# A change to a kernel

A Trainium2 kernel in Tile. Each change is traced through the code before it is run; then its result is given, and at the end why.

## The inputs

From the reference program:

~~~python
kernel_name = 'mk_decoder_postln_d2_seqx_r4_32e19d'
~~~

The reference program's inputs, by name, type and shape:

~~~text
x: float32 [32, 100, 256]
ctx_1024: float32 [32, 361, 256]
fside_BxSxS2_0: float32 [32, 100, 361]
L0_attn_w_qkv: float32 [768, 256]
L0_attn_b_qkv: float32 [768]
L0_attn_w_o: float32 [256, 256]
L0_attn_b_o: float32 [256]
L0_xattn_Wq: float32 [256, 256]
L0_xattn_bq: float32 [256]
L0_xattn_Wk: float32 [256, 256]
L0_xattn_bk: float32 [256]
L0_xattn_Wv: float32 [256, 256]
L0_xattn_bv: float32 [256]
L0_xattn_Wo: float32 [256, 256]
L0_xattn_bo: float32 [256]
L0_xattn_distance_scaling: float32 []
L0_ffn_weight: float32 [256, 256]
L0_ffn_ln_gamma: float32 [256]
L0_ffn_ln_beta: float32 [256]
L1_attn_Wq: float32 [16, 16]
L1_attn_Wk: float32 [16, 16]
L1_attn_Wv: float32 [16, 16]
L1_attn_W_out: float32 [256, 256]
L1_attn_b_out: float32 [256]
L1_xattn_Wq: float32 [256, 256]
L1_xattn_bq: float32 [256]
L1_xattn_Wk: float32 [256, 256]
L1_xattn_bk: float32 [256]
L1_xattn_Wv: float32 [256, 256]
L1_xattn_bv: float32 [256]
L1_xattn_Wo: float32 [256, 256]
L1_xattn_bo: float32 [256]
L1_ffn_Wg: float32 [256, 8]
L1_ffn_bg: float32 [8]
L1_ffn_W1: float32 [8, 256, 256]
L1_ffn_b1: float32 [8, 256]
L1_ffn_W2: float32 [8, 256, 256]
L1_ffn_b2: float32 [8, 256]
~~~

## The kernel

This version passes the check below.

~~~python
from contextlib import ExitStack
import numpy as np
import concourse.bass as bass
import concourse.tile as tile
from concourse import bass_isa, mybir
from concourse.masks import make_identity
from concourse._compat import with_exitstack
F32 = mybir.dt.float32
I32 = mybir.dt.int32
AF = mybir.ActivationFunctionType
ALU = mybir.AluOpType
AX = mybir.AxisListType
B, S, D, H, DH = 32, 100, 256, 16, 16
SK = 361
E = 8
P = 128
NC2 = D // P
NG = 4
KCH = [(0, 120), (120, 120), (240, 122)]
SLOTS = 5
GROUP = 4
ROW = D + 2
WROW = 2 * NC2 * D + NC2
PER_EXPERT = B * S // P
BLOCKS = PER_EXPERT + E - 1
BLOCKS_AT_MOST = E * PER_EXPERT + E - 1
FILLS = 23
NO_TOKEN = 1.0e6
LAYER = (0, SLOTS * B + 20)
LOWEST = -3.4028235e38
QB = 128.0
FFN_EPS = 1e-05
def head(g, j):
    return 8 * (g // 2) + 2 * j + g % 2
class Step:
    def __init__(self, scores, turn, sums):
        self.scores, self.turn, self.sums = scores, turn, sums
@with_exitstack
def decoder_kernel(ctx: ExitStack, tc: tile.TileContext, a: dict, out: bass.AP):
    nc = tc.nc
    const = ctx.enter_context(tc.tile_pool(name="const", bufs=1))
    state = ctx.enter_context(tc.tile_pool(name="state", bufs=1))
    x_all = state.tile([S, B, ROW], F32, name="x_all")
    xs = [x_all[:, b, :D] for b in range(B)]
    xnT = state.tile([P, NC2, B, S], F32, name="xnT")
    absmax = state.tile([P, B], F32, name="absmax")
    regions = tc.dram_tile([BLOCKS_AT_MOST * P, ROW], F32, name="regions")
    table = state.tile([P, 2, BLOCKS], I32, name="table")
    mhalf = const.tile([P, 1], F32, name="mhalf")
    nc.gpsimd.memset(mhalf, -0.5)
    def layer_norm_scale(pool, src, eps, kind, tag):
        n = src.shape[0]
        st = pool.tile([n, 6], F32, tag="ln_st", name=f"st_{tag}")
        nc.vector.bn_stats(st, src)
        mv = pool.tile([n, 2], F32, tag=f"ln_mv_{kind}", name=f"mv_{tag}")
        nc.vector.bn_aggr(mv, st)
        rs = pool.tile([n, 1], F32, tag=f"ln_rs_{kind}", name=f"rs_{tag}")
        nc.gpsimd.tensor_scalar_add(rs, mv[:, 1:2], eps)
        nc.gpsimd.tensor_tensor(rs, rs, mhalf[:n], ALU.pow)
        return mv[:, 0:1], rs
    def centre_and_scale(dst, src, scale):
        nc.vector.tensor_scalar(dst, src, scale[0], scale[1], ALU.subtract, ALU.mult)
    with ExitStack() as att:
        w1 = att.enter_context(tc.tile_pool(name="w1", bufs=1))
        w2 = att.enter_context(tc.tile_pool(name="w2", bufs=2))
        sm = att.enter_context(tc.tile_pool(name="sm", bufs=4))
        ps_s = att.enter_context(tc.tile_pool(name="ps_s", bufs=1, space=bass.MemoryType.PSUM))
        ps_r = att.enter_context(tc.tile_pool(name="ps_r", bufs=4, space=bass.MemoryType.PSUM))
        att.enter_context(tc.manual_schedule())
        def bank(tag):
            return ps_r.tile([P, 512], F32, tag="r", name=f"r_{tag}")
        def split(t, n):
            return t.rearrange("p (n s) -> p n s", n=n)
        nc.scalar.preload_act_table_set("natural_log_exp_and_others")
        ident = const.tile([P, P], F32, name="ident")
        make_identity(nc, ident)
        tiny = const.tile([P, 1], F32, name="tiny")
        nc.gpsimd.memset(tiny, 1e-09)
        nc.gpsimd.memset(absmax, 0.0)
        ids = const.tile([S, B], I32, name="ids")
        nc.gpsimd.iota(ids, [[S, B]], base=0, channel_multiplier=1)
        nc.vector.tensor_copy(x_all[:, :, D + 1], ids)
        no_token = const.tile([P, ROW], F32, name="no_token")
        nc.gpsimd.memset(no_token, 0.0)
        nc.gpsimd.memset(no_token[:, D + 1:], NO_TOKEN)
        c = {}
        def load(*names, eng=None):
            for n in names:
                c[n] = const.tile(list(a[n].shape), F32, name=f"c_{n}")
                (eng or nc.sync).dma_start(c[n], a[n])
        def load_row(*names, eng=None):
            for n in names:
                w = a[n].shape[1]
                c[n] = const.tile([P, w], F32, name=f"c_{n}")
                (eng or nc.sync).dma_start(c[n], a[n].to_broadcast([P, w]))
        nc.sync.dma_start(xs[0], a["x"][0])
        load("l0s_wq", "l0s_wk")
        load("parity", "l0s_bq", "l0s_bk", "l0s_bv", "l0x_bq", "l0x_bk", "l0x_bv", "l1x_bq", "l1x_bk", "l1x_bv",
             eng=nc.scalar)
        load("l0s_wv")
        load("l0s_wo", "l0x_wk", eng=nc.scalar)
        for b in range(1, 4):
            nc.sync.dma_start(xs[b], a["x"][b])
        load_row("l0s_bo", "dscale", "l0x_bo")
        load("l0x_wv", "l0x_wq")
        load("l0x_wo", "ffn_w", eng=nc.scalar)
        load_row("ffn_g", "ffn_b")
        def load_late():
            load("l1s_wq", "l1s_wk", "l1s_wv", "l1s_wo", "l1x_wq", "l1x_wk", "l1x_wv", "l1x_wo", "wg")
            load_row("l1s_bo", "l1x_bo", "bg", "rank", "base", "order")
            load("below")
        ndist = const.tile([P, 1], F32, name="ndist")
        nc.vector.tensor_scalar(ndist, c["dscale"], -1.0, None, ALU.mult)
        nc.vector.tensor_tensor(ndist, ndist, c["dscale"], ALU.min)
        def masked(scale, bias, name):
            sc = const.tile([P, 2], F32, name=f"{name}_scale")
            nc.vector.tensor_scalar(sc, c["parity"], scale, None, ALU.mult)
            if bias is None:
                return sc, None
            bs = const.tile([P, 2, NC2], F32, name=f"{name}_bias")
            for p in range(2):
                nc.vector.tensor_scalar(bs[:, p, :], bias, sc[:, p:p + 1], None, ALU.mult)
            return sc, bs
        qm = {("s", 0): masked(1.0 / 16.0, c["l0s_bq"], "qm_s0"), ("x", 0): masked(0.25, c["l0x_bq"], "qm_x0"),
              ("s", 1): masked(1.0 / 16.0, None, "qm_s1"), ("x", 1): masked(0.25, c["l1x_bq"], "qm_x1")}
        def fold_value_bias(n):
            wide = w1.tile([P, NC2, P], F32, tag="fold", name=f"fold_{n}")
            nc.vector.tensor_copy(wide, c[n + "_bv"].unsqueeze(2).to_broadcast([P, NC2, P]))
            ps = bank(f"fold_{n}")[:, :D]
            for k in range(NC2):
                nc.tensor.matmul(ps, lhsT=wide[:, k, :], rhs=c[n + "_wo"][:, k, :], start=(k == 0), stop=(k == NC2 - 1))
            nc.vector.tensor_tensor(c[n + "_bo"], ps, c[n + "_bo"], ALU.add)
        def pair(shape, name):
            return [w1.tile(shape, F32, name=f"{name}_{i}") for i in range(2)]
        v_self = pair([P, H, 32], "v_self")
        v_cross = pair([P, len(KCH), H, 32], "v_cross")
        pr_cross = pair([S, NG, SK + 1], "pr")
        for t in v_self:
            nc.gpsimd.memset(t[:, :, DH:], 1.0)
        for t in v_cross:
            nc.gpsimd.memset(t[:, :, :, DH:], 1.0)
        for t in pr_cross:
            nc.gpsimd.memset(t[:, :, SK:], 0.0)
        zero = const.tile([S, SK], F32, name="zero")
        nc.gpsimd.memset(zero, 0.0)
        def next_tile(tiles):
            tiles.append(tiles.pop(0))
            return tiles[-1]
        live = {}
        def transpose_rows(src, kind, tag, dst=None):
            ps = bank(f"x_{kind}{tag}")[:, :NC2 * S]
            for k in range(NC2):
                nc.tensor.transpose(ps[:, k * S:(k + 1) * S], src[:, k * P:(k + 1) * P], ident[:S, :S])
            if dst is None:
                dst = w2.tile([P, NC2, S], F32, tag=f"xT_{kind}", name=f"xT_{kind}{tag}")
            nc.scalar.copy(dst, split(ps, NC2))
            return dst
        def project(ps, w, srcT):
            for m in range(NC2):
                if len(w.shape) == 2:
                    nc.tensor.matmul(ps[:, m, :], lhsT=w, rhs=srcT[:, m, :], start=True, stop=True)
                    continue
                for k in range(NC2):
                    nc.tensor.matmul(ps[:, m, :], lhsT=w[:, k, m * P:(m + 1) * P], rhs=srcT[:, k, :],
                                     start=(k == 0), stop=(k == NC2 - 1))
        def mask_queries(ps, kind, l, tag):
            scale, bias = qm[kind, l]
            qz = w2.tile([P, 2, NC2, S], F32, tag=f"qz_{kind}", name=f"qz_{kind}_{tag}")
            for p in range(2):
                if bias is None:
                    nc.scalar.activation(qz[:, p], ps, AF.Identity, scale=scale[:, p:p + 1])
                else:
                    nc.vector.scalar_tensor_tensor(qz[:, p], ps, scale[:, p:p + 1],
                                                   bias[:, p, :].unsqueeze(2).to_broadcast([P, NC2, S]),
                                                   ALU.mult, ALU.add)
            return qz
        def score(dst, qz, kT, g, j):
            k, p = divmod(g, 2)
            rows = slice(32 * j, 32 * j + 32)
            nc.tensor.matmul(dst, lhsT=qz[rows, p, k, :], rhs=kT[rows, k, :], start=True, stop=True)
        def score_banks(tag):
            return ps_s.tile([P, NG, 512], F32, tag="s", name=f"sc_{tag}")
        def normalised(avs, tag):
            psn = bank(f"n_{tag}")[:S].rearrange("p (h r) -> p h r", r=32)
            for g in range(NG):
                nc.tensor.transpose(psn[:, g * NG:(g + 1) * NG, :].rearrange("p h r -> p (h r)"), avs[:, g, :], ident)
            rc = sm.tile([S, H], F32, tag="rc", name=f"rc_{tag}")
            nc.vector.reciprocal(rc, psn[:, :, DH])
            o = w2.tile([S, H, DH], F32, tag="o", name=f"o_{tag}")
            nc.vector.tensor_tensor(o, psn[:, :, :DH], rc.unsqueeze(2).to_broadcast([S, H, DH]), ALU.mult)
            return o
        def add_share(share, kind, b, tag):
            y = w2.tile([S, D], F32, tag=f"y_{kind}", name=f"y_{kind}{tag}")
            nc.gpsimd.tensor_tensor(y, xs[b], share[:S], ALU.add)
            return y
        def residual(oT, w_o, y, weight, kind, tag):
            pso = bank(f"o_{kind}{tag}")[:S, :D]
            for k in range(NC2):
                nc.tensor.matmul(pso, lhsT=oT[:, k, :], rhs=w_o[:, k, :], start=(k == 0), stop=(k == NC2 - 1))
            nc.vector.scalar_tensor_tensor(y, y, weight, pso, ALU.mult, ALU.add)
            return layer_norm_scale(sm, y, 1e-05, kind, f"{kind}{tag}")
        def self_step(l, b):
            t, tag = live[l, b], f"s{l}_{b}"
            def scores():
                sc = score_banks(tag)
                sg = sc[:S, :, :NG * S].rearrange("p j (g k) -> p j g k", k=S)
                for g in range(NG):
                    for j in range(NG):
                        score(sg[:, j, g, :], t["qz_s"], t["kT_s"], g, j)
                pr = w1.tile([S, NG, NG, S], F32, tag="prs", name=f"pr_{tag}")
                mx = sm.tile([S, NG, NG], F32, tag="mx", name=f"mx_{tag}")
                nc.vector.tensor_reduce(mx, sg, AX.X, ALU.max)
                def centre():
                    nc.vector.tensor_tensor(pr, sg, mx.unsqueeze(3).to_broadcast([S, NG, NG, S]), ALU.subtract)
                t["pr_s"] = pr
                return [centre]
            def turn(i):
                if i == 0:
                    t["pT_s"] = w1.tile([S, NG, NG, S], F32, tag="pTs", name=f"pT_{tag}")
                for g in ((0, 1), (2,), (3,))[i]:
                    pt = split(bank(f"t_{tag}_{g}")[:S, :NG * S], NG)
                    for j in range(NG):
                        nc.tensor.transpose(pt[:, j, :], t["pr_s"][:, j, g, :], ident[:S, :S])
                    nc.scalar.activation(t["pT_s"][:, g], pt, AF.Exp)
            def sums():
                av = split(bank(f"a_{tag}")[:, :NG * S], NG)
                for g in range(NG):
                    for j in range(NG):
                        nc.tensor.matmul(av[32 * j:32 * j + 32, g, :], lhsT=t["v_s"][:S, head(g, j), :],
                                         rhs=t["pT_s"][:, g, j, :], start=True, stop=True)
                t["av_s"] = w2.tile([P, NG, S], F32, tag="avs_s", name=f"avs_{tag}")
                nc.scalar.copy(t["av_s"], av)
            return Step(scores, turn, sums)
        def cross_step(l, b, g):
            t, tag = live[l, b], f"x{l}_{b}_{g}"
            def scores():
                sc = score_banks(tag)[:S, :, :SK]
                for j in range(NG):
                    score(sc[:, j, :], t["qz_x"], t["kT_x"], g, j)
                pr = t["pr_x", g] = next_tile(pr_cross)
                bias = zero if l else t["bias"]
                def centre(j):
                    def do():
                        mx = sm.tile([S, 1], F32, tag="mxx", name=f"mx_{tag}_{j}")
                        nc.vector.tensor_tensor_reduce(pr[:, j, :SK], sc[:, j, :], bias, 1.0, LOWEST, ALU.add, ALU.max, mx)
                        nc.gpsimd.tensor_tensor(pr[:, j, :SK], pr[:, j, :SK], mx.to_broadcast([S, SK]), ALU.subtract)
                    return do
                return [centre(j) for j in range(NG)]
            def turn(i):
                k0, n = KCH[i]
                if i == 0:
                    t["pT_x", g] = w2.tile([P, len(KCH), NG, S], F32, tag="pT", name=f"pT_{tag}")
                pt = split(bank(f"t_{tag}_{i}")[:, :NG * S], NG)
                for j in range(NG):
                    nc.tensor.transpose(pt[:n, j, :], t["pr_x", g][:, j, k0:k0 + n], ident[:S, :S])
                nc.scalar.activation(t["pT_x", g][:n, i], pt[:n], AF.Exp)
            def sums():
                if g == 0:
                    t["av_x"] = w2.tile([P, NG, S], F32, tag="avs_x", name=f"avs_{tag}")
                av = bank(f"a_{tag}")[:, :S]
                for i, (k0, n) in enumerate(KCH):
                    n = min(n, SK - k0)
                    for j in range(NG):
                        nc.tensor.matmul(av[32 * j:32 * j + 32, :], lhsT=t["v_x"][:n, i, head(g, j), :],
                                         rhs=t["pT_x", g][:n, i, j, :], start=(i == 0), stop=(i == len(KCH) - 1))
                nc.scalar.copy(t["av_x"][:, g, :], av)
            return Step(scores, turn, sums)
        plan, steps = {}, {}
        def at(slot, place, do):
            plan.setdefault((slot, place), []).append(do)
        def plan_batch(l, b):
            start = LAYER[l] + SLOTS * b
            early = LAYER[l] + (2 * b - 8 if b < 4 else SLOTS * (b - 4) + 2)
            t = live[l, b] = {}
            pre, sx = ("l0s", "l0x") if l == 0 else ("l1s", "l1x")
            tag = f"{l}_{b}"
            def keep(key, f):
                def do():
                    t[key] = f()
                return do
            def load_ctx():
                ct = w2.tile([P, NC2, SK], F32, tag="ctx", name=f"ctx_{tag}")
                nc.sync.dma_start(ct, a["ctxT"][b])
                return ct
            def load_dist():
                d = w2.tile([S, SK], F32, tag="dist", name=f"dist_{tag}")
                nc.sync.dma_start(d, a["dist"][b])
                return d
            def distance_bias():
                nc.scalar.activation(t["bias"], t["bias"], AF.Ln, bias=tiny[:S])
                nc.scalar.activation(t["bias"], t["bias"], AF.Identity, scale=ndist[:S])
            def clipped():
                xq = w2.tile([P, NC2, S], F32, tag="xq", name=f"xq_{b}")
                nc.vector.tensor_scalar(xq, xnT[:, :, b, :], xscale, QB - FFN_EPS, ALU.mult, ALU.min)
                nc.vector.tensor_scalar(xq, xq, -QB + FFN_EPS, None, ALU.max)
                return xq
            def feed_forward():
                psf = bank(f"f_{b}")[:S, :D]
                for k in range(NC2):
                    nc.tensor.matmul(psf, lhsT=t["xq"][:, k, :], rhs=wq[:, k, :], start=(k == 0), stop=(k == NC2 - 1))
                y = t["y_f"] = w2.tile([S, D], F32, tag="y_f", name=f"y_f{b}")
                nc.vector.scalar_tensor_tensor(y, psf, yscale[:S], xs[b], ALU.mult, ALU.add)
                return layer_norm_scale(sm, y, 1e-05, "f", f"f_{b}")
            def self_queries():
                t["qk"] = split(bank(f"qk_{tag}")[:, :4 * S], 4)
                project(t["qk"][:, :2, :], c[pre + "_wq"], t["xT"])
                t["qz_s"] = mask_queries(t["qk"][:, :2, :], "s", l, tag)
            def self_keys():
                ps = t["qk"][:, 2:, :]
                project(ps, c[pre + "_wk"], t["xT"])
                kT = t["kT_s"] = w2.tile([P, NC2, S], F32, tag="kT_s", name=f"kT_s{tag}")
                if l:
                    nc.scalar.copy(kT, ps)
                else:
                    for m in range(NC2):
                        nc.scalar.activation(kT[:, m, :], ps[:, m, :], AF.Identity, bias=c["l0s_bk"][:, m:m + 1])
            def self_values():
                w = c[pre + "_wv"]
                ps = bank(f"v_{tag}")[:S, :D]
                for k in range(NC2):
                    if len(w.shape) == 2:
                        nc.tensor.matmul(ps[:, k * P:(k + 1) * P], lhsT=t["xT"][:, k, :], rhs=w, start=True, stop=True)
                    else:
                        nc.tensor.matmul(ps, lhsT=t["xT"][:, k, :], rhs=w[:, k, :], start=(k == 0), stop=(k == NC2 - 1))
                v = next_tile(v_self)
                nc.scalar.copy(v[:S, :, :DH], ps.rearrange("p (h d) -> p h d", d=DH))
                return v
            def cross_queries():
                ps = split(bank(f"q_{tag}")[:, :NC2 * S], NC2)
                project(ps, c[sx + "_wq"], t["x2T"])
                return mask_queries(ps, "x", l, tag)
            def cross_keys(m):
                if m == 0:
                    t["kT_x"] = w2.tile([P, NC2, SK], F32, tag="kT_x", name=f"kT_x{tag}")
                ps = bank(f"k_{tag}_{m}")[:, :SK]
                for k in range(NC2):
                    nc.tensor.matmul(ps, lhsT=c[sx + "_wk"][:, k, m * P:(m + 1) * P], rhs=t["ctx"][:, k, :],
                                     start=(k == 0), stop=(k == NC2 - 1))
                nc.scalar.activation(t["kT_x"][:, m, :], ps, AF.Identity, bias=c[sx + "_bk"][:, m:m + 1])
            def cross_values(i):
                k0, n = KCH[i]
                n = min(n, SK - k0)
                if i == 0:
                    t["v_x"] = next_tile(v_cross)
                if i != 1:
                    t["psv"] = bank(f"v_{tag}_{i}")
                ps = t["psv"][:n, (i % 2) * D:(i % 2 + 1) * D]
                for k in range(NC2):
                    nc.tensor.matmul(ps, lhsT=t["ctx"][:, k, k0:k0 + n], rhs=c[sx + "_wv"][:, k, :],
                                     start=(k == 0), stop=(k == NC2 - 1))
                if i == 1:
                    nc.scalar.copy(t["v_x"][:n, 0:2, :, :DH],
                                   t["psv"][:n].rearrange("p (i h d) -> p i h d", i=2, d=DH))
                elif i == 2:
                    nc.scalar.copy(t["v_x"][:n, 2, :, :DH], ps.rearrange("p (h d) -> p h d", d=DH))
            def feed_forward_input():
                xn = t["xn"] = w2.tile([S, D], F32, tag="xn", name=f"xn_{b}")
                mean, rs = t["ln_n"]
                nc.vector.scalar_tensor_tensor(xn, xs[b], mean, c["ffn_g"][:S], ALU.subtract, ALU.mult)
                nc.vector.scalar_tensor_tensor(xn, xn, rs, c["ffn_b"][:S], ALU.mult, ALU.add)
                nc.vector.tensor_reduce(absmax[:S, b:b + 1], xn, AX.X, ALU.max, apply_absolute_value=True)
            def router():
                first, n = group_of(b)
                if b == first:
                    routed["logits"] = w2.tile([S, GROUP, E], F32, tag="logits", name=f"logits_{b}")
                ps = bank(f"l_{b}")[:S, :E]
                for k in range(NC2):
                    nc.tensor.matmul(ps, lhsT=t["x3T"][:, k, :], rhs=c["wg"][:, k, :], start=(k == 0), stop=(k == NC2 - 1))
                nc.vector.tensor_tensor(routed["logits"][:, b - first, :], ps, c["bg"][:S], ALU.add)
            def flat(o):
                return o.rearrange("p h d -> p (h d)")
            kv = start - 5
            if l and b < 2:
                kv = LAYER[l] - 18 + 2 * b
            at(kv - 5 if kv == start - 5 else kv - 2, 0, keep("ctx", load_ctx))
            if l == 0:
                if b > 3:
                    at(early - 10, 0, lambda: nc.sync.dma_start(xs[b], a["x"][b]))
                at(start - 7, 0, keep("bias", load_dist))
                at(start - 4, 3, distance_bias)
            else:
                at(early - 7, 2, keep("xq", clipped))
                at(early - 6, 1, keep("ln_f", feed_forward))
                at(early - 5, 1, lambda: centre_and_scale(xs[b], t["y_f"], t["ln_f"]))
            at(early - 4, 0, keep("xT", lambda: transpose_rows(xs[b], "s", tag)))
            at(early - 3, 0, self_queries)
            at(early - 3, 1, self_keys)
            at(early - 2, 1, keep("v_s", self_values))
            steps[early] = self_step(l, b)
            at(early, 0, keep("y_s", lambda: add_share(c[pre + "_bo"], "s", b, tag)))
            at(early + 1, 0, keep("o_s", lambda: normalised(t["av_s"], f"s{tag}")))
            at(early + 1, 3, keep("oT_s", lambda: transpose_rows(flat(t["o_s"]), "os", tag)))
            at(early + 2, 2, keep("ln_s", lambda: residual(t["oT_s"], c[pre + "_wo"], t["y_s"], 1.0 if l else 2.0, "s", tag)))
            at(early + 3, 2, lambda: centre_and_scale(xs[b], t["y_s"], t["ln_s"]))
            at(start - 4, 0, keep("x2T", lambda: transpose_rows(xs[b], "x", tag)))
            at(start - 4, 2, keep("qz_x", cross_queries))
            at(kv, 2, lambda: cross_keys(0))
            at(kv + 1, 1, lambda: cross_keys(1))
            at(kv + 2, 2, lambda: cross_values(0))
            at(kv + 2, 3, lambda: cross_values(1))
            at(kv + 3, 1, lambda: cross_values(2))
            for g in range(NG):
                steps[start + (0, 1, 3, 4)[g]] = cross_step(l, b, g)
            at(start + 5, 0, keep("y_x", lambda: add_share(c[sx + "_bo"], "x", b, tag)))
            at(start + 5, 2, keep("o_x", lambda: normalised(t["av_x"], f"x{tag}")))
            at(start + 6, 0, keep("oT_x", lambda: transpose_rows(flat(t["o_x"]), "ox", tag)))
            at(start + 7, 1, keep("ln_x", lambda: residual(t["oT_x"], c[sx + "_wo"], t["y_x"], 1.0, "x", tag)))
            at(start + 8, 1, lambda: centre_and_scale(xs[b], t["y_x"], t["ln_x"]))
            if l == 0:
                at(start + 8, 2, keep("ln_n", lambda: layer_norm_scale(sm, xs[b], 0.001, "n", f"n_{b}")))
                at(start + 9, 3, feed_forward_input)
                at(start + 11, 3, lambda: transpose_rows(t["xn"], "n", tag, dst=xnT[:, :, b, :]))
            else:
                at(start + 9, 0, keep("x3T", lambda: transpose_rows(xs[b], "m", tag)))
                at(start + 10, 1, router)
                first, n = group_of(b)
                if b == first + n - 1:
                    at(start + 10, 3, lambda: probabilities(first, n))
                    at(start + 11, 3, lambda: places(first, n))
                    for i in range(n):
                        at(start + 12 + i, 1, lambda i=i: send(first + i))
        routed = {}
        ones = const.tile([S, P], F32, name="ones")
        nc.gpsimd.memset(ones, 1.0)
        sofar = const.tile([S, E], F32, name="sofar")
        nc.gpsimd.memset(sofar, 0.0)
        row = const.tile([S, B], F32, name="row")
        place = const.tile([S, B], I32, name="place")
        def group_of(b):
            if b == B - 1:
                return b, 1
            first = b // GROUP * GROUP
            return first, min(GROUP, B - 1 - first)
        def over_experts(t):
            return t.unsqueeze(2).to_broadcast([S, t.shape[1], E])
        def probabilities(first, n):
            lg = routed["logits"][:, :n, :]
            col = sm.tile([S, GROUP], F32, tag="col", name=f"col_{first}")[:, :n]
            nc.vector.tensor_reduce(col, lg, AX.X, ALU.max)
            nc.vector.tensor_tensor(lg, lg, over_experts(col), ALU.subtract)
            nc.scalar.activation(lg, lg, AF.Exp)
            nc.vector.tensor_reduce(col, lg, AX.X, ALU.add)
            nc.vector.reciprocal(col, col)
            nc.vector.tensor_tensor(lg, lg, over_experts(col), ALU.mult)
            top = x_all[:, first:first + n, D]
            nc.vector.tensor_reduce(top, lg, AX.X, ALU.max)
            hot = routed["hot"] = w2.tile([S, GROUP, E], F32, tag="hot", name=f"hot_{first}")[:, :n, :]
            nc.vector.tensor_tensor(hot, lg, over_experts(top), ALU.is_equal)
            nc.vector.tensor_tensor(hot, hot, c["rank"][:S].unsqueeze(1).to_broadcast([S, n, E]), ALU.mult)
            nc.vector.tensor_reduce(col, hot, AX.X, ALU.max)
            nc.vector.tensor_tensor(hot, hot, over_experts(col), ALU.is_equal)
        def places(first, n):
            hot = routed["hot"]
            ahead = w2.tile([S, GROUP, E], F32, tag="ahead", name=f"ahead_{first}")[:, :n, :]
            for i in range(n):
                nc.vector.tensor_copy(ahead[:, i, :], sofar)
                nc.vector.tensor_tensor(sofar, sofar, hot[:, i, :], ALU.add)
            ps = bank(f"p_{first}")[:S, :n * E]
            for k, (w, v) in enumerate(((c["below"], hot), (ones[:, :S], ahead))):
                nc.tensor.matmul(ps, lhsT=w, rhs=v.rearrange("p g e -> p (g e)"), start=(k == 0), stop=(k == 1))
            ps = ps.rearrange("p (g e) -> p g e", e=E)
            nc.vector.tensor_tensor(ahead, ps, c["base"][:S].unsqueeze(1).to_broadcast([S, n, E]), ALU.add)
            nc.vector.tensor_tensor(ahead, ahead, hot, ALU.mult)
            nc.vector.tensor_reduce(row[:, first:first + n], ahead, AX.X, ALU.add)
        def scatter(group, **kw):
            i = nc.gpsimd.indirect_dma_start(in_offset=None, **kw).ins
            tc.declare_no_dep(i, group=group, reason="every token has a row of its own")
            tc.add_to_no_dep_group(group, i)
        def send(b):
            nc.gpsimd.tensor_copy(place[:, b:b + 1], row[:, b:b + 1])
            scatter("regions", out=regions, out_offset=bass.IndirectOffsetOnAxis(ap=place[:, b:b + 1], axis=0),
                    in_=x_all[:, b, :])
        def fill(i):
            n = BLOCKS_AT_MOST // FILLS
            nc.sync.dma_start(regions[i * n * P:(i + 1) * n * P].rearrange("(p r) w -> p r w", p=P),
                              no_token.unsqueeze(1).to_broadcast([P, n, ROW]))
        def block_table():
            ps = bank("counts")[:, :E]
            nc.tensor.matmul(ps, lhsT=ones, rhs=sofar, start=True, stop=True)
            full = w1.tile([P, E, B], F32, tag="full", name="full")
            nc.vector.tensor_tensor(full[:, :, :PER_EXPERT], ps.unsqueeze(2).to_broadcast([P, E, PER_EXPERT]),
                                    c["order"][:, :PER_EXPERT].unsqueeze(1).to_broadcast([P, E, PER_EXPERT]), ALU.is_gt)
            n = sm.tile([P, E], F32, tag="tb_n", name="tb_n")
            nc.vector.tensor_reduce(n, full[:, :, :PER_EXPERT], AX.X, ALU.add)
            upto = sm.tile([P, E], F32, tag="tb_upto", name="tb_upto")
            nc.vector.tensor_copy(upto[:, 0:1], n[:, 0:1])
            for e in range(1, E):
                nc.vector.tensor_tensor(upto[:, e:e + 1], upto[:, e - 1:e], n[:, e:e + 1], ALU.add)
            nc.vector.tensor_scalar(upto, upto, float(P), None, ALU.mult)
            nc.vector.tensor_scalar(n, n, -float(P), float(B * S), ALU.mult, ALU.add)
            past = w1.tile([P, BLOCKS, E], F32, tag="past", name="past")
            nc.vector.tensor_tensor(past, c["order"].unsqueeze(2).to_broadcast([P, BLOCKS, E]),
                                    upto.unsqueeze(1).to_broadcast([P, BLOCKS, E]), ALU.is_ge)
            col = sm.tile([P, BLOCKS], F32, tag="tb_col", name="tb_col")
            nc.vector.tensor_reduce(col, past, AX.X, ALU.add)
            nc.vector.tensor_scalar(table[:, 1, :], col, float(E - 1), None, ALU.min)
            nc.vector.tensor_tensor(past, past, n.unsqueeze(1).to_broadcast([P, BLOCKS, E]), ALU.mult)
            nc.vector.tensor_reduce(col, past, AX.X, ALU.add)
            nc.vector.tensor_tensor(table[:, 0, :], col, c["order"], ALU.add)
        def run_slots():
            slots = [s for s, _ in plan]
            for s in range(min(slots), max(slots) + 1):
                def side(place):
                    for do in plan.get((s, place), ()):
                        do()
                ahead, nxt, now = (steps.get(s + d) for d in (2, 1, 0))
                centre = ahead.scores() if ahead else []
                for do in centre[:2]:
                    do()
                side(0)
                for do in centre[2:]:
                    do()
                for i in range(3):
                    if nxt:
                        nxt.turn(i)
                    if i < 2:
                        side(i + 1)
                if now:
                    now.sums()
                side(3)
        small = {n: const.tile([P, k], F32, name=n) for n, k in (("wq", NC2 * D), ("beta", 1), ("thr", 2), ("asum", 1),
                                                                ("gmax", 1), ("gamma", 1), ("xscale", 1), ("yscale", 1))}
        wq = small["wq"].rearrange("p (k d) -> p k d", k=NC2)
        beta, thr, asum, gmax, gamma, xscale, yscale = (small[n] for n in ("beta", "thr", "asum", "gmax", "gamma",
                                                                           "xscale", "yscale"))
        def round_weights():
            nc.vector.tensor_reduce(asum, c["ffn_w"], AX.XY, ALU.add, apply_absolute_value=True)
            nc.gpsimd.partition_all_reduce(beta, asum, P, bass_isa.ReduceOp.add)
            nc.vector.tensor_scalar(beta, beta, 1.0 / (D * D), None, ALU.mult)
            nc.vector.tensor_scalar(thr[:, 0:1], beta, FFN_EPS, 0.5, ALU.add, ALU.mult)
            nc.vector.tensor_scalar(thr[:, 1:2], thr[:, 0:1], -1.0, None, ALU.mult)
            nc.vector.tensor_scalar(wq, c["ffn_w"], thr[:, 1:2], None, ALU.is_lt)
            nc.vector.scalar_tensor_tensor(wq, c["ffn_w"], thr[:, 0:1], wq, ALU.is_gt, ALU.subtract)
        def scale_of_all():
            nc.vector.tensor_reduce(gmax, absmax, AX.X, ALU.max)
            nc.gpsimd.partition_all_reduce(gamma, gmax, P, bass_isa.ReduceOp.max)
            nc.vector.reciprocal(xscale, gamma)
            nc.vector.tensor_scalar(xscale, xscale, QB, None, ALU.mult)
            nc.vector.tensor_scalar(yscale, gamma, beta, 1.0 / QB, ALU.mult, ALU.mult)
        fold_value_bias("l0s")
        nc.vector.tensor_scalar(c["l0s_bo"], c["l0s_bo"], 0.5, None, ALU.mult)
        fold_value_bias("l0x")
        for l in range(2):
            for b in range(B):
                plan_batch(l, b)
        at(2, 0, load_late)
        for i in range(FILLS):
            at(SLOTS * (i + 5), 3, lambda i=i: fill(i))
        at(14, 3, round_weights)
        at(18, 3, lambda: fold_value_bias("l1x"))
        at(SLOTS * B + 4, 3, scale_of_all)
        run_slots()
        block_table()
    with ExitStack() as moe:
        mw = moe.enter_context(tc.tile_pool(name="mw", bufs=1))
        m2 = moe.enter_context(tc.tile_pool(name="m2", bufs=2))
        m4 = moe.enter_context(tc.tile_pool(name="m4", bufs=4))
        ps_m = moe.enter_context(tc.tile_pool(name="ps_m", bufs=2, space=bass.MemoryType.PSUM))
        moe.enter_context(tc.manual_schedule())
        b2 = mw.tile([P, E, D], F32, name="b2")
        nc.sync.dma_start(b2, a["b2"].to_broadcast([P, E * D]).rearrange("p (e d) -> p e d", e=E))
        y_all = mw.tile([P, BLOCKS, D], F32, name="y_all")
        to_all = mw.tile([P, BLOCKS], I32, name="to_all")
        blocks = [{} for _ in range(BLOCKS)]
        def load_block(i):
            t = blocks[i]
            first = nc.values_load(table[0:1, 0, i:i + 1], engines=(mybir.EngineType.SP,), min_val=0,
                                   max_val=(BLOCKS_AT_MOST - 1) * P)
            t["e"] = nc.values_load(table[0:1, 1, i:i + 1], engines=(mybir.EngineType.SP, mybir.EngineType.DVE),
                                    min_val=0, max_val=E - 1)
            t["x"] = m4.tile([P, ROW], F32, tag="xb", name=f"xb_{i}")
            nc.sync.dma_start(t["x"], regions[bass.ds(first, P), :])
            t["w"] = m4.tile([P, WROW], F32, tag="wb", name=f"wb_{i}")
            nc.sync.dma_start(t["w"], a["experts"][bass.ds(t["e"], 1)].rearrange("o p n -> (o p) n"))
        def turn_block(i):
            t = blocks[i]
            ps = ps_m.tile([P, NC2, P], F32, tag="t", name=f"bt_{i}")
            for k in range(NC2):
                nc.tensor.transpose(ps[:, k, :], t["x"][:, k * P:(k + 1) * P], ident)
            t["xT"] = m2.tile([P, NC2, P], F32, tag="bxT", name=f"bxT_{i}")
            nc.scalar.copy(t["xT"], ps)
        def first_layer(i):
            t = blocks[i]
            ps = ps_m.tile([P, NC2, P], F32, tag="h", name=f"bh_{i}")
            t["hT"] = m2.tile([P, NC2, P], F32, tag="bhT", name=f"bhT_{i}")
            for m in range(NC2):
                for k in range(NC2):
                    nc.tensor.matmul(ps[:, m, :], lhsT=t["w"][:, k * D + m * P:k * D + (m + 1) * P], rhs=t["xT"][:, k, :],
                                     start=(k == 0), stop=(k == NC2 - 1))
            for m in range(NC2):
                nc.scalar.activation(t["hT"][:, m, :], ps[:, m, :], AF.Gelu, bias=t["w"][:, 2 * NC2 * D + m:2 * NC2 * D + m + 1])
        def second_layer(i):
            t = blocks[i]
            ps = ps_m.tile([P, D], F32, tag="o", name=f"bo_{i}")
            for m in range(NC2):
                nc.tensor.matmul(ps, lhsT=t["hT"][:, m, :], rhs=t["w"][:, (NC2 + m) * D:(NC2 + m + 1) * D],
                                 start=(m == 0), stop=(m == NC2 - 1))
            nc.vector.tensor_copy(to_all[:, i:i + 1], t["x"][:, D + 1:])
            y = t["y"] = y_all[:, i, :]
            nc.vector.tensor_tensor(y, ps, b2[:, bass.ds(t["e"], 1), :].rearrange("p o d -> p (o d)"), ALU.add)
            nc.vector.scalar_tensor_tensor(y, y, t["x"][:, D:D + 1], t["x"][:, :D], ALU.mult, ALU.add)
            t["ln"] = layer_norm_scale(m4, y, 1e-05, "b", f"b_{i}")
        def store_block(i):
            t = blocks[i]
            centre_and_scale(t["y"], t["y"], t["ln"])
            scatter("out", out=out.rearrange("b s d -> (b s) d"),
                    out_offset=bass.IndirectOffsetOnAxis(ap=to_all[:, i:i + 1], axis=0), in_=t["y"],
                    bounds_check=B * S - 1, oob_is_err=False)
        for i in range(-3, BLOCKS + 1):
            for f, d in ((load_block, 3), (turn_block, 2), (first_layer, 1), (second_layer, 0), (store_block, -1)):
                if 0 <= i + d < BLOCKS:
                    f(i + d)
def _rows(w):
    return np.ascontiguousarray(w.reshape(NC2, P, -1).transpose(1, 0, 2))
def _bias_rows(v):
    return v.reshape(NC2, P).T
def _by_group(w):
    return w.reshape(H, DH, -1)[[head(g, j) for g in range(NG) for j in range(NG)]].reshape(D, -1)
def _diagonal(w):
    t = np.zeros((8, DH, 8, DH), np.float32)
    for h in range(8):
        t[h, :, h, :] = w.T
    return t.reshape(P, P)
def _laid_out(i):
    a = {}
    a["x"] = i["x"]
    a["ctxT"] = i["ctx_1024"].reshape(B, SK, NC2, P).transpose(0, 3, 2, 1)
    a["dist"] = i["fside_BxSxS2_0"]
    a["dscale"] = i["L0_xattn_distance_scaling"].reshape(1, 1)
    w, v = i["L0_attn_w_qkv"], i["L0_attn_b_qkv"]
    a["l0s_wq"], a["l0s_wk"], a["l0s_wv"] = _rows(w[:D].T), _rows(w[D:2 * D].T), _rows(w[2 * D:].T)
    a["l0s_bq"], a["l0s_bk"], a["l0s_bv"] = (_bias_rows(t) for t in (v[:D], v[D:2 * D], _by_group(v[2 * D:])))
    a["l0s_wo"], a["l0s_bo"] = _rows(_by_group(i["L0_attn_w_o"].T)), i["L0_attn_b_o"].reshape(1, D)
    for n, k, t in (("l0x", "L0_xattn_", True), ("l1x", "L1_xattn_", False)):
        wq, wk, wv, wo = (i[k + f"W{c}"].T if t else i[k + f"W{c}"] for c in "qkvo")
        a[n + "_wq"], a[n + "_wk"], a[n + "_wv"] = _rows(wq), _rows(wk), _rows(wv)
        a[n + "_bq"], a[n + "_bk"] = _bias_rows(i[k + "bq"]), _bias_rows(i[k + "bk"])
        a[n + "_bv"] = _bias_rows(_by_group(i[k + "bv"]))
        a[n + "_wo"], a[n + "_bo"] = _rows(_by_group(wo)), i[k + "bo"].reshape(1, D)
    a["ffn_w"] = _rows(i["L0_ffn_weight"])
    a["ffn_g"], a["ffn_b"] = i["L0_ffn_ln_gamma"].reshape(1, D), i["L0_ffn_ln_beta"].reshape(1, D)
    a["l1s_wq"], a["l1s_wk"] = _diagonal(i["L1_attn_Wq"]), _diagonal(i["L1_attn_Wk"])
    a["l1s_wv"] = _diagonal(i["L1_attn_Wv"])
    a["l1s_wo"], a["l1s_bo"] = _rows(_by_group(i["L1_attn_W_out"].T)), i["L1_attn_b_out"].reshape(1, D)
    a["wg"], a["bg"] = _rows(i["L1_ffn_Wg"]), i["L1_ffn_bg"].reshape(1, E)
    w = (i[f"L1_ffn_{n}"].reshape(E, NC2, P, D).transpose(0, 2, 1, 3).reshape(E, P, NC2 * D) for n in ("W1", "W2"))
    a["experts"] = np.concatenate([*w, i["L1_ffn_b1"].reshape(E, NC2, P).transpose(0, 2, 1)], axis=2)
    a["b2"] = i["L1_ffn_b2"].reshape(1, E * D)
    a["parity"] = np.stack([np.arange(P) // DH % 2 == p for p in range(2)], 1).astype(np.float32)
    a["rank"] = np.arange(E, 0, -1, dtype=np.float32).reshape(1, E)
    a["base"] = (B * S * np.arange(E, dtype=np.float32)).reshape(1, E)
    a["order"] = (P * np.arange(BLOCKS, dtype=np.float32)).reshape(1, BLOCKS)
    a["below"] = np.triu(np.ones((S, S), np.float32), 1)
    return {n: np.ascontiguousarray(t) for n, t in a.items()}
def kernel(**inputs):
    import concourse.bacc as bacc
    from concourse.bass_utils import run_bass_kernel_spmd
    nc = bacc.Bacc("TRN2", target_bir_lowering=False, num_devices=1)
    laid = _laid_out({n: np.asarray(t) for n, t in inputs.items()})
    aps = {n: nc.dram_tensor(f"in_{n}_dram", t.shape, F32, kind="ExternalInput").ap() for n, t in laid.items()}
    out = nc.dram_tensor("out_0_dram", (B, S, D), F32, kind="ExternalOutput").ap()
    with tile.TileContext(nc) as tc:
        decoder_kernel(tc, aps, out)
    r = run_bass_kernel_spmd(nc, [{f"in_{n}_dram": t for n, t in laid.items()}], core_ids=[0])
    return r.results[0]["out_0_dram"]
~~~

## The check

Each version is built for the chip and then run in the instruction-level simulator with its race detector on. The run must end, and the outputs must be finite and agree with the reference within bounds. A version can fail by a data race, a semaphore race, a deadlock, NaN or inf, wrong values, a read of memory that it has not written, or a refusal by the build. The simulator fills memory that was never written with NaN and refuses most reads of bytes that still belong to an earlier tile. Tile gives a tile its slot at its first write; tiles of one tag take their slots in the order in which the code first writes them, while other ready work may be reordered; a deadlock over slots is found when the kernel is built.

## Change 1, to the kernel above

~~~diff
--- before.py
+++ after.py
@@ -302,28 +302,26 @@
                 nc.vector.scalar_tensor_tensor(y, psf, yscale[:S], xs[b], ALU.mult, ALU.add)
                 return layer_norm_scale(sm, y, 1e-05, "f", f"f_{b}")
             def self_queries():
-                t["qk"] = split(bank(f"qk_{tag}")[:, :4 * S], 4)
-                project(t["qk"][:, :2, :], c[pre + "_wq"], t["xT"])
-                t["qz_s"] = mask_queries(t["qk"][:, :2, :], "s", l, tag)
+                ps = split(bank(f"q_{tag}")[:, :NC2 * S], NC2)
+                project(ps, c[pre + "_wq"], t["xT"])
+                t["qz_s"] = mask_queries(ps, "s", l, tag)
+                if l:
+                    t["kT_s"] = t["xT"]
             def self_keys():
-                ps = t["qk"][:, 2:, :]
-                project(ps, c[pre + "_wk"], t["xT"])
+                ps = split(bank(f"k_{tag}")[:, :NC2 * S], NC2)
+                project(ps, c["l0s_wk"], t["xT"])
                 kT = t["kT_s"] = w2.tile([P, NC2, S], F32, tag="kT_s", name=f"kT_s{tag}")
-                if l:
-                    nc.scalar.copy(kT, ps)
-                else:
-                    for m in range(NC2):
-                        nc.scalar.activation(kT[:, m, :], ps[:, m, :], AF.Identity, bias=c["l0s_bk"][:, m:m + 1])
+                for m in range(NC2):
+                    nc.scalar.activation(kT[:, m, :], ps[:, m, :], AF.Identity, bias=c["l0s_bk"][:, m:m + 1])
             def self_values():
-                w = c[pre + "_wv"]
-                ps = bank(f"v_{tag}")[:S, :D]
-                for k in range(NC2):
-                    if len(w.shape) == 2:
-                        nc.tensor.matmul(ps[:, k * P:(k + 1) * P], lhsT=t["xT"][:, k, :], rhs=w, start=True, stop=True)
-                    else:
-                        nc.tensor.matmul(ps, lhsT=t["xT"][:, k, :], rhs=w[:, k, :], start=(k == 0), stop=(k == NC2 - 1))
                 v = next_tile(v_self)
-                nc.scalar.copy(v[:S, :, :DH], ps.rearrange("p (h d) -> p h d", d=DH))
+                src = xs[b]
+                if l == 0:
+                    src = bank(f"v_{tag}")[:S, :D]
+                    for k in range(NC2):
+                        nc.tensor.matmul(src, lhsT=t["xT"][:, k, :], rhs=c["l0s_wv"][:, k, :], start=(k == 0),
+                                         stop=(k == NC2 - 1))
+                nc.scalar.copy(v[:S, :, :DH], src.rearrange("p (h d) -> p h d", d=DH))
                 return v
             def cross_queries():
                 ps = split(bank(f"q_{tag}")[:, :NC2 * S], NC2)
@@ -384,10 +382,11 @@
                 at(early - 5, 1, lambda: centre_and_scale(xs[b], t["y_f"], t["ln_f"]))
             at(early - 4, 0, keep("xT", lambda: transpose_rows(xs[b], "s", tag)))
             at(early - 3, 0, self_queries)
-            at(early - 3, 1, self_keys)
+            if l == 0:
+                at(early - 3, 1, self_keys)
             at(early - 2, 1, keep("v_s", self_values))
             steps[early] = self_step(l, b)
-            at(early, 0, keep("y_s", lambda: add_share(c[pre + "_bo"], "s", b, tag)))
+            at(early - 2, 0, keep("y_s", lambda: add_share(c[pre + "_bo"], "s", b, tag)))
             at(early + 1, 0, keep("o_s", lambda: normalised(t["av_s"], f"s{tag}")))
             at(early + 1, 3, keep("oT_s", lambda: transpose_rows(flat(t["o_s"]), "os", tag)))
             at(early + 2, 2, keep("ln_s", lambda: residual(t["oT_s"], c[pre + "_wo"], t["y_s"], 1.0 if l else 2.0, "s", tag)))
@@ -513,11 +512,9 @@
                 for i in range(3):
                     if nxt:
                         nxt.turn(i)
-                    if i < 2:
-                        side(i + 1)
+                    side(i + 1)
                 if now:
                     now.sums()
-                side(3)
         small = {n: const.tile([P, k], F32, name=n) for n, k in (("wq", NC2 * D), ("beta", 1), ("thr", 2), ("asum", 1),
                                                                 ("gmax", 1), ("gamma", 1), ("xscale", 1), ("yscale", 1))}
         wq = small["wq"].rearrange("p (k d) -> p k d", k=NC2)
@@ -537,6 +534,14 @@
             nc.vector.reciprocal(xscale, gamma)
             nc.vector.tensor_scalar(xscale, xscale, QB, None, ALU.mult)
             nc.vector.tensor_scalar(yscale, gamma, beta, 1.0 / QB, ALU.mult, ALU.mult)
+        def fold_heads():
+            ps = bank("fold_q")[:, :P]
+            nc.tensor.matmul(ps, lhsT=c["l1s_wq"], rhs=c["l1s_wk"], start=True, stop=True)
+            nc.scalar.copy(c["l1s_wq"], ps)
+            ps = split(bank("fold_v"), NC2)
+            for k in range(NC2):
+                nc.tensor.matmul(ps[:, k, :], lhsT=c["l1s_wv"], rhs=c["l1s_wo"][:, k, :], start=True, stop=True)
+            nc.scalar.copy(c["l1s_wo"], ps)
         fold_value_bias("l0s")
         nc.vector.tensor_scalar(c["l0s_bo"], c["l0s_bo"], 0.5, None, ALU.mult)
         fold_value_bias("l0x")
@@ -548,6 +553,7 @@
             at(SLOTS * (i + 5), 3, lambda i=i: fill(i))
         at(14, 3, round_weights)
         at(18, 3, lambda: fold_value_bias("l1x"))
+        at(22, 3, fold_heads)
         at(SLOTS * B + 4, 3, scale_of_all)
         run_slots()
         block_table()
@@ -555,6 +561,7 @@
         mw = moe.enter_context(tc.tile_pool(name="mw", bufs=1))
         m2 = moe.enter_context(tc.tile_pool(name="m2", bufs=2))
         m4 = moe.enter_context(tc.tile_pool(name="m4", bufs=4))
+        m8 = moe.enter_context(tc.tile_pool(name="m8", bufs=8))
         ps_m = moe.enter_context(tc.tile_pool(name="ps_m", bufs=2, space=bass.MemoryType.PSUM))
         moe.enter_context(tc.manual_schedule())
         b2 = mw.tile([P, E, D], F32, name="b2")
@@ -564,13 +571,14 @@
         blocks = [{} for _ in range(BLOCKS)]
         def load_block(i):
             t = blocks[i]
+            why = "the table's rows and experts are within these bounds for any counts"
             first = nc.values_load(table[0:1, 0, i:i + 1], engines=(mybir.EngineType.SP,), min_val=0,
-                                   max_val=(BLOCKS_AT_MOST - 1) * P)
+                                   max_val=(BLOCKS_AT_MOST - 1) * P, skip_runtime_bounds_check_because=why)
             t["e"] = nc.values_load(table[0:1, 1, i:i + 1], engines=(mybir.EngineType.SP, mybir.EngineType.DVE),
-                                    min_val=0, max_val=E - 1)
-            t["x"] = m4.tile([P, ROW], F32, tag="xb", name=f"xb_{i}")
+                                    min_val=0, max_val=E - 1, skip_runtime_bounds_check_because=why)
+            t["x"] = m8.tile([P, ROW], F32, tag="xb", name=f"xb_{i}")
             nc.sync.dma_start(t["x"], regions[bass.ds(first, P), :])
-            t["w"] = m4.tile([P, WROW], F32, tag="wb", name=f"wb_{i}")
+            t["w"] = m8.tile([P, WROW], F32, tag="wb", name=f"wb_{i}")
             nc.sync.dma_start(t["w"], a["experts"][bass.ds(t["e"], 1)].rearrange("o p n -> (o p) n"))
         def turn_block(i):
             t = blocks[i]
@@ -606,8 +614,8 @@
             scatter("out", out=out.rearrange("b s d -> (b s) d"),
                     out_offset=bass.IndirectOffsetOnAxis(ap=to_all[:, i:i + 1], axis=0), in_=t["y"],
                     bounds_check=B * S - 1, oob_is_err=False)
-        for i in range(-3, BLOCKS + 1):
-            for f, d in ((load_block, 3), (turn_block, 2), (first_layer, 1), (second_layer, 0), (store_block, -1)):
+        for i in range(-6, BLOCKS + 1):
+            for f, d in ((load_block, 6), (turn_block, 2), (first_layer, 1), (second_layer, 0), (store_block, -1)):
                 if 0 <= i + d < BLOCKS:
                     f(i + d)
 def _rows(w):
@@ -619,7 +627,7 @@
 def _diagonal(w):
     t = np.zeros((8, DH, 8, DH), np.float32)
     for h in range(8):
-        t[h, :, h, :] = w.T
+        t[h, :, h, :] = w
     return t.reshape(P, P)
 def _laid_out(i):
     a = {}
@@ -639,8 +647,7 @@
         a[n + "_wo"], a[n + "_bo"] = _rows(_by_group(wo)), i[k + "bo"].reshape(1, D)
     a["ffn_w"] = _rows(i["L0_ffn_weight"])
     a["ffn_g"], a["ffn_b"] = i["L0_ffn_ln_gamma"].reshape(1, D), i["L0_ffn_ln_beta"].reshape(1, D)
-    a["l1s_wq"], a["l1s_wk"] = _diagonal(i["L1_attn_Wq"]), _diagonal(i["L1_attn_Wk"])
-    a["l1s_wv"] = _diagonal(i["L1_attn_Wv"])
+    a["l1s_wq"], a["l1s_wk"], a["l1s_wv"] = (_diagonal(i[f"L1_attn_W{c}"]) for c in "qkv")
     a["l1s_wo"], a["l1s_bo"] = _rows(_by_group(i["L1_attn_W_out"].T)), i["L1_attn_b_out"].reshape(1, D)
     a["wg"], a["bg"] = _rows(i["L1_ffn_Wg"]), i["L1_ffn_bg"].reshape(1, E)
     w = (i[f"L1_ffn_{n}"].reshape(E, NC2, P, D).transpose(0, 2, 1, 3).reshape(E, P, NC2 * D) for n in ("W1", "W2"))
~~~

### Trace

1. The diff, hunk by hunk.
 - `self_queries`/`self_keys`: the shared `qk` bank becomes one `r` bank each. In layer 1 `t["kT_s"]` aliases the `xT_s` tile.
 - `self_values`: layer 1 copies `xs[b]` into `v_self`.
 - Plan: `self_keys` runs only for l == 0, and `add_share` for `y_s` (w2, tag `y_s`) moves from slot `early` to `early - 2`.
 - `run_slots`: `side(3)` now runs before `now.sums()`.
 - `fold_heads` is new at (22, 3), with two `r` banks, and rewrites `l1s_wq` and `l1s_wo`.
 - Expert phase: `m8` (8 buffers) for `xb` and `wb`, loads 6 ahead, runtime bounds checks skipped.
 - Host: `_diagonal` stores `w` untransposed.

2. Query/key folding. Is the algebra right? `lhsT=l1s_wq, rhs=l1s_wk` gives blockdiag(Wq^T Wk). `project` then forms its transpose times x, Wk^T Wq x. The dot product with raw x_k is x_q^T Wq^T Wk x_k, which is the old score. The parity mask still zeroes the other head in each 32 rows, and there is no bias in layer 1. This closes.

3. Value folding. The old value is Wv x per head, then W_out by group. The new `l1s_wo` block is Wv^T Wo_h, and every 16-row block uses the same Wv, so group order does not matter. `split(bank("fold_v"), NC2)` is [128, 2, 256], exactly one 2 KiB bank. The second `start=True` clears only bits, and neither half accumulates further, so both halves survive.

4. Timing of the fold. `load_late` is at slot 2, the fold at 22, and the first layer-1 use is near 172 - 3 = 169. Only `c["l1s_wq"]` and `c["l1s_wo"]` are rewritten, each after the matmuls that read it. Tile orders those accesses.

5. Aliased `xT_s`, 2 buffers. For spacing 2 (b < 4), xT(b) is written at e-4 and last read by `scores` at the start of slot e-2. xT(b+2) is written at e. The slot is free by then.

6. `self_values` in layer 1 reads `xs[b]` at (e-2, 1). It was written at (e-5, 1) by `centre_and_scale` and is next changed at (e+3, 2). The copied values are the intended ones.

7. `side(3)` before `sums`. Does any place-3 task read this slot's sums? `oT_s` at (e+1, 3) reads `o_s` from (e+1, 0), which reads sums of slot e. `cross_values(1)` writes a `v_cross` tile other than the one in use. `scale_of_all` at (164, 3) follows `feed_forward_input` of b=31 at (155+9, 3) in list order, since `plan_batch` ran earlier. None needs the current sums.

8. The moved `add_share`. Its sources are ready: `xs[0..3]` are loaded up front, later ones at early-10, and `l0s_bo` is folded before `run_slots`. The remaining question is the destination: `y = w2.tile(..., tag=f"y_{kind}")`, with `w2` at `bufs=2`. How many `y_s` tiles are live?
 - Batch 0, early = -8: y first written at (-10, 0), read and rewritten by `residual` at (-6, 2), last read by `centre_and_scale(xs[b], t["y_s"], t["ln_s"])` at (-5, 2).
 - Batch 1, early = -6: y written at (-8, 0), last read at (-3, 2).
 - Batch 2, early = -4: y written at (-6, 0).
 At (-6, 0) both slots are held: batch 0 still needs its residual at (-6, 2) and centring at (-5, 2).

9. Before the change batch 2 wrote y at (-4, 0), after (-5, 2), so two buffers were exactly enough. Now the third tile comes first in program order.

10. Can the wait resolve by itself? The third y's first write is `nc.gpsimd.tensor_tensor(y, xs[b], share[:S], ALU.add)` on GpSimd. It needs batch 0's centring on VectorE. That needs `rs`, made by `nc.gpsimd.tensor_scalar_add(rs, ...)` and the `pow` instruction, both issued at (-6, 2), later on the same GpSimd stream. Under `tc.manual_schedule()` the engine takes instructions in written order, as the slot plan assumes: `prs`, `pTs` and the score banks with one buffer are all reused only after their last read in that order. The cycle is y(2) add → centring of batch 0 → `rs` on GpSimd → behind the y(2) add. The definition of `manual_schedule` is not printed; a scheduler free to hoist the two `rs` instructions would escape the cycle.

11. Steady state. For b ≥ 4 spacing is 5: y(b) is written at e-2 and freed at e+3, y(b+2) at e+8. Only the dense batches at the start of each layer trip; layer 1 repeats the pattern (early 172, 174, 176: third y at 174, first release at 175).

12. PSUM `r` banks. At (22, 3) `psv` for b=5 is open from (22, 2), and its `cross_values(1)` runs before `fold_heads` in the list and completes it with a copy. The fold's two banks are each evacuated by the next ScalarE copy. The split `q` and `k` banks are evacuated at once. No bank is held across four others without a release.

13. Expert phase. `load_block(i+6)` is issued while blocks i to i+5 are live: seven of eight slots. Per partition `xb` is 8 x 1032 and `wb` 8 x 4104 bytes, about 41 KB. Added to `y_all` 32 KiB, `b2` 8 KiB, `x_all` 33 KB and `xnT` 25.6 KB, with `w1`/`w2` closed, this leaves ample room. The table's experts are clamped to E-1, and rows stay inside the regions, so dropping the runtime check alters nothing.

14. Weighing. The algebra, the aliasing, the reordered side work and the deeper loads all close. The one fault is the `y_s` slot cycle, met at slot -6 of the first layer and independent of data. It should be found while the kernel is built, before any value is computed. The forecast is a deadlock over slots.

Verdict before the run: it deadlocks (chance of passing: 6 in 100).

### Result

The version deadlocked.

~~~text
DeadlockException: Deadlock detected!
Tile y_s0_2_441 (needed by I-442, InstTensorTensor from kernel.py::194) is waiting for a slot of tag 'y_s' of pool 'w2' (bufs=2); all of that tag's slots are held by y_s0_0_259, y_s0_1_332.
Tile ctx_0_2_814 (needed by I-815, InstDMACopy from kernel.py::283) is waiting for a slot of tag 'ctx' of pool 'w2' (bufs=2); all of that tag's slots are held by ctx_0_0_257, ctx_0_1_482.
If the tiles on a line above must be live at the same time, raise bufs= for their tag or give some of them another tag.
  line 669, in kernel: with tile.TileContext(nc) as tc:
~~~

## Trying a fix

Steps 8 to 10 found this fault: `y_s0_2_441` waits in pool `w2`, whose `bufs=2` slots hold `y_s0_0_259` and `y_s0_1_332`. At `early - 2` three tiles overlap, so a third buffer is owed; `ctx_0_2_814` likely waits behind the same stall.

~~~diff
--- before.py
+++ after.py
@@ -64,4 +64,5 @@
         w1 = att.enter_context(tc.tile_pool(name="w1", bufs=1))
         w2 = att.enter_context(tc.tile_pool(name="w2", bufs=2))
+        w3 = att.enter_context(tc.tile_pool(name="w3", bufs=3))
         sm = att.enter_context(tc.tile_pool(name="sm", bufs=4))
         ps_s = att.enter_context(tc.tile_pool(name="ps_s", bufs=1, space=bass.MemoryType.PSUM))
@@ -191,5 +192,5 @@
             return o
         def add_share(share, kind, b, tag):
-            y = w2.tile([S, D], F32, tag=f"y_{kind}", name=f"y_{kind}{tag}")
+            y = w3.tile([S, D], F32, tag=f"y_{kind}", name=f"y_{kind}{tag}")
             nc.gpsimd.tensor_tensor(y, xs[b], share[:S], ALU.add)
             return y
~~~

Batch 3 first writes at (-4, 0), after batch 0's centring at (-5, 2), so three slots suffice; layer 1 keeps the same spacing. Tags `y_s` and `y_x` each gain 1 KiB per partition, on an estimated 209,000 bytes against about 213,000 usable. `ctx` for batch 2 is loaded at slot 0, after batch 0's last use at -2, so its wait should clear. The remaining risk is a value or space fault not yet reached. Chance of passing: 88 in 100.

The patched version passed the check.

The passing run confirms that a third `y_s` buffer removes the slot cycle and that the space holds; the patched version was not run on a chip. The patch cures the fault and gives up no overlap and no part of the change. It costs 1 KiB per partition for `y_s` and another for `y_x`, whose tiles did not need it. Moving the adds of the first four batches of each layer back to `early` should also mend it.

## Why change 1 failed

Under `tc.manual_schedule()`, a tile's first write waits until a slot of its tag is free, so that write must not stand ahead of an instruction that the slot's release needs, whether on its own engine or, on another engine, through an instruction that waits for the write. The rule comes from slot allocation at first write and from the written order in each engine. Before the change, batch 2's add at (-4, 0) followed batch 0's release at (-5, 2), so two buffers were enough.

On a chip. The build stops while the instructions are being ordered, so no program exists and nothing reaches a chip.

The trace in hindsight. The forecast was right, and for the real cause. Steps 8 to 10 decided it and hold.

Step 10 rested on the unprinted `manual_schedule`. The deadlock settles that the `rs` instructions did not escape the cycle. No run reached step 11's layer-1 cycle in its failing form; the patched version passes with the same spacing and three buffers. The folds, the earlier `side(3)`, the skipped bounds checks and the deeper loads remain in the patched version, which passed as a whole; none was tested alone.

To carry over. When a tile's first write is moved earlier in a hand-ordered slot plan, list first write and last read for the most closely spaced iterations, and compare the live count with `bufs`. Then check whether the release depends on an instruction written later on the waiting engine, or on one that stands on another engine behind an instruction that waits for the new tile.
